# A change to a kernel

A Trainium2 kernel in raw Bass. Each change is traced through the code before it is run; then its result is given, and at the end why.

## The inputs

From the reference program:

~~~python
kernel_name = 'mk_hybrid_d1_jaxref_r8_b0eea7'
~~~

The reference program's inputs, by name, type and shape:

~~~text
L0_attn_a_x: float32 [4, 1024, 128]
L0_attn_a_Wv: float32 [128, 256]
L0_attn_a_bv: float32 [256]
L0_attn_a_Wg: float32 [128, 256]
L0_attn_a_bg: float32 [256]
L0_attn_a_Win: float32 [128, 128]
L0_attn_a_bin_: float32 [128]
L0_attn_a_Wout: float32 [256, 128]
L0_attn_a_bout: float32 [128]
L0_attn_a_g_qq: float32 [128]
L0_attn_a_b_qq: float32 [128]
L0_attn_a_g_qk: float32 [128]
L0_attn_a_b_qk: float32 [128]
L0_attn_a_g_lq: float32 [128]
L0_attn_a_b_lq: float32 [128]
L0_attn_a_g_lk: float32 [128]
L0_attn_a_b_lk: float32 [128]
L0_attn_b_q_w: float32 [16, 64, 128]
L0_attn_b_q_b: float32 [16, 1, 64]
L0_attn_b_k_w: float32 [16, 64, 128]
L0_attn_b_k_b: float32 [16, 1, 64]
L0_attn_b_v_w: float32 [16, 64, 128]
L0_attn_b_v_b: float32 [16, 1, 64]
L0_attn_b_l_w: float32 [128, 1024]
L0_attn_b_l_b: float32 [1, 128]
L0_ffn_Wr: float32 [128, 8]
L0_ffn_W1: float32 [8, 128, 512]
L0_ffn_b1: float32 [8, 512]
L0_ffn_W2: float32 [8, 512, 128]
L0_ffn_b2: float32 [8, 128]
~~~

## The kernel

This version passes the check below. Parts that the changes do not touch are left out, as marked.

~~~python
from contextlib import ExitStack
import concourse.bass as bass
from concourse import mybir
F32 = mybir.dt.float32
F32R = mybir.dt.float32r
BF16 = mybir.dt.bfloat16
U32 = mybir.dt.uint32
I32 = mybir.dt.int32
ALU = mybir.AluOpType
ACT = mybir.ActivationFunctionType
X_AXIS = mybir.AxisListType.X
P = 128
B = 4
S = 1024
T = S // P
HALF = 512
GROUP = 32
INNER = 256
EH = INNER // P
E = 8
CAP = int(S / E * 1.25)
HID = 512
HC = HID // P
SLOTS = E * CAP
ST = SLOTS // P
HEADS = 16
HD = 64
PAIRS = HEADS // 2
EPS = 1e-5
NEWTON = 3
SKIPPED = float(4 * B * SLOTS)
WQ, WK, WV, BQ, BK, BV, WCOLS = 0, P, 2 * P, 3 * P, 3 * P + 1, 3 * P + 2, 4 * P + 2
def bass_hybrid(nc, x, wv, bv, wg, win, wout, bout, cols_a, wr, w1, b1, w2, b2, wqkv, bqk, bvv, wl, bl, out):
    with ExitStack() as keep:
        def sb(name, shape, dt=F32, stack=keep):
            return stack.enter_context(nc.sbuf_tensor(name, shape, dt))
        def sem(name):
            return keep.enter_context(nc.semaphore(name))
        bank = keep.enter_context(nc.psum_tensor("bank", [P, 8, HALF], F32))
        xres = sb("xres", [P, B * T, P])
        xhat = sb("xhat", [P, T, P])
        xhat_r = sb("xhat_r", [P, T, P])
        xT = sb("xT", [P, S])
        xT_r = sb("xT_r", [P, S])
        ident = sb("ident", [P, P])
        stats = sb("stats", [P, 2 * T, 6])
# ... lines 47 to 57 left out
        before = sb("before", [P, P], BF16)
        ones = sb("ones", [P, P], BF16)
        rev = sb("rev", [P, E])
        rowbase = sb("rowbase", [P, B, E])
        bl_sb = sb("bl_sb", [P, P])
        bout_sb = sb("bout_sb", [P, P])
        xslots = nc.dram_tensor("xslots", [B * SLOTS, P], F32, kind="Internal").ap()
        yslots = nc.dram_tensor("yslots", [B * SLOTS, P], F32, kind="Internal").ap()
        load_x0 = sem("load_x0")
        load_x = sem("load_x")
        load_a = sem("load_a")
        load_f = sem("load_f")
        load_c = sem("load_c")
        consts = sem("consts")
        pool_step = sem("pool_step")
        dve_step = sem("dve_step")
        zeroed = sem("zeroed")
        ln_xhat = sem("ln_xhat")
        ln_tr = sem("ln_tr")
        ln_xT = sem("ln_xT")
        a_xproj, a_gproj, a_vproj, a_lktr = sem("a_xproj"), sem("a_gproj"), sem("a_vproj"), sem("a_lktr")
        a_sq, a_sl, a_kv, a_o, a_out = sem("a_sq"), sem("a_sl"), sem("a_kv"), sem("a_o"), sem("a_out")
        a_xs, a_gs, a_v, a_lkt, a_usq = sem("a_xs"), sem("a_gs"), sem("a_v"), sem("a_lkt"), sem("a_usq")
        a_feat, a_vbias, a_u, a_at = sem("a_feat"), sem("a_vbias"), sem("a_u"), sem("a_at")
# ... lines 82 to 86 left out
        c_stage = [sem("c_stage0"), sem("c_stage1")]
        c_proj, c_hi, c_pev, c_dup = (sem(n) for n in ("c_proj", "c_hi", "c_pev", "c_dup"))
        c_qk, c_max, c_exp, c_vs, c_av = (sem(n) for n in ("c_qk", "c_max", "c_exp", "c_vs", "c_av"))
        c_ctx, c_out, c_res = sem("c_ctx"), sem("c_out"), sem("c_res")
        stored = sem("stored")
        scaled = sem("scaled")
        waits = sem("waits")
        def hold(engine, s, value):
            engine.wait_ge(s, value)
            engine.sem_inc(waits, 1)
# ... lines 97 to 99 left out
            def wait(self):
                self.engine.wait_ge(self.sem, self.n)
            def done(self, ins):
                self.n = self.n + 1
                ins.then_inc(self.sem, 1)
            def then(self, ins):
                self.done(ins)
                self.wait()
        per_row = {
            ln_xhat: T, ln_tr: T, ln_xT: 2,
            a_xproj: 2, a_gproj: 4, a_vproj: T, a_lktr: T, a_sq: T, a_sl: T, a_kv: T - 1, a_o: 2 * T, a_out: T,
            a_xs: 2, a_gs: 4, a_v: 4, a_lkt: 2, a_usq: 2, a_feat: 4, a_vbias: 4, a_u: 2, a_at: 2, a_state: T - 1,
            a_gated: 4, a_res: 2,
# ... lines 113 to 115 left out
            c_qk: 2 * T * PAIRS, c_max: 2 * T * PAIRS, c_exp: 2 * T * PAIRS, c_vs: T * PAIRS, c_av: T * PAIRS,
            c_ctx: 2 * PAIRS, c_out: 2 * PAIRS, c_res: 2 * PAIRS,
        }
        def norms_vector(v, step, norms, m=None):
            def row_tile(b, t):
                return xres[:, bass.ds(b * T + t, 1), :].rearrange("p a c -> p (a c)")
            w = len(norms) * T
            for i, (n, b, xh) in enumerate(norms):
                for t in range(T):
                    step.done(nc.vector.bn_stats(stats[:, i * T + t, :], row_tile(b, t)))
            hold(v, dve_step, step.n)
            for t in range(w):
                ins = nc.vector.bn_aggr(meanvar[:, t, :], stats[:, t, :])
            step.then(ins)
            y, z = rstd[:, 0:w], newton[:, 0:w]
            step.then(nc.vector.tensor_scalar(varp[:, 0:w], meanvar[:, 0:w, 1], EPS, None, ALU.add))
            step.done(nc.vector.tensor_scalar(half_var[:, 0:w], varp[:, 0:w], -0.5, None, ALU.mult))
            step.then(nc.vector.tensor_scalar(z.bitcast(I32), varp[:, 0:w].bitcast(I32), 1, None, ALU.arith_shift_right))
            step.then(nc.vector.tensor_tensor(y.bitcast(I32), magic[:, 0:w], z.bitcast(I32), ALU.subtract))
            for _ in range(NEWTON):
                step.then(nc.vector.tensor_tensor(z, y, y, ALU.mult))
                step.then(nc.vector.tensor_tensor(z, z, half_var[:, 0:w], ALU.mult))
                step.then(nc.vector.scalar_tensor_tensor(out=y, in0=z, scalar=1.5, in1=y, op0=ALU.add, op1=ALU.mult))
            if m is not None:
                hold(v, f_ld, 16 * m)
            for i, (n, b, xh) in enumerate(norms):
                if not (isinstance(n, int) and n == 1):
                    v.wait_ge(ln_tr, (n - 1) * T)
                for t in range(T):
                    c = i * T + t
                    nc.vector.tensor_scalar(xh[:, t, :], row_tile(b, t), meanvar[:, c, 0:1], rstd[:, c:c + 1],
                                            ALU.subtract, ALU.mult).then_inc(ln_xhat, 1)
        def bias_vector(v, step, n, b, bias):
            xb = xres[:, bass.ds(b * T, T), :]
            v.wait_ge(ln_xhat, (n + 1) * T)
            step.done(nc.vector.tensor_tensor(xb, xb, bias[:].unsqueeze(1).to_broadcast([P, T, P]), ALU.add))
        def ln_tensor(pe, n, xh, bk):
            for t in range(T):
                pe.wait_ge(ln_xhat, n * T + t + 1)
                nc.tensor.transpose(bank[:, bk + t // 4, (t % 4) * P:(t % 4 + 1) * P], xh[:, t, :], ident[:]).then_inc(ln_tr, 1)
        def ln_scalar(a, n, dst, bk):
            for h in range(2):
                a.wait_ge(ln_tr, n * T + 4 * (h + 1))
                nc.scalar.activation(dst[:, h * HALF:(h + 1) * HALF], bank[:, bk + h, :], ACT.Copy).then_inc(ln_xT, 1)
        def cols(i, n=P):
            return slice(i * n, (i + 1) * n)
# ... lines 162 to 180 left out
        hT = sb("hT", [P, 2, HC, CAP], stack=stage_f)
        yT = sb("yT", [P, SLOTS], stack=stage_f)
        yg = sb("yg", [P, 2, T, P], stack=stage_f)
        LN_ROUTE, LN_MAIN = 0, 5
        TR = [(2, 0, 4), (3, 4, 8), (4, 8, ST)]
        def over_e(t):
            return t.unsqueeze(2).to_broadcast([P, T, E])
# ... lines 188 to 247 left out
            def beside(e):
                if e == 3:
                    positions(pe, m)
# ... lines 251 to 253 left out
        def probs_scalar(a, m):
            a.wait_ge(f_sub, m + 1)
            nc.scalar.activation(ex[:], lg[:], ACT.Exp).then_inc(f_exp, 1)
        def behind_scalar(a, m, n, with_experts):
            def beside(e):
                if e == 3:
                    ln_scalar(a, n, xT_r, LN_ROUTE)
                if e == 5:
                    probs_scalar(a, m)
            if with_experts:
                experts_scalar(a, m - 1, beside)
            else:
                for e in (3, 5):
                    beside(e)
            ln_scalar(a, n + 1, xT, LN_MAIN)
        def last_behind_scalar(a, m, n):
            ln_scalar(a, n, xT_r, LN_ROUTE)
            probs_scalar(a, m)
            experts_scalar(a, m - 1, lambda e: None)
# ... lines 273 to 336 left out
        ROUTE_STEPS = 4 + 5 + 1 + 5 + 3 + 4 + 3
        def norm_steps(rows):
            return rows * T + 5 + 3 * NEWTON
# ... lines 340 to 371 left out
        def load_slots(sp, m, b):
            hold(sp, f_st, 16 * m)
            hold(sp, f_sc, 256 * m)
            sp.dma_start(slots_sb[:], xslots[bass.ds(b * SLOTS, SLOTS), :].rearrange("(i p) c -> p i c", p=P)).then_inc(f_ld, 16)
        def store_slots(sp, m, b):
            hold(sp, f_ys, 3 * (m + 1))
            sp.dma_start(yslots[bass.ds(b * SLOTS, SLOTS), :].rearrange("(i p) c -> p i c", p=P), slots_sb[:]).then_inc(f_st, 16)
        stage_a = ExitStack()
        wv_sb = sb("wv_sb", [P, INNER], stack=stage_a)
        wg_sb = sb("wg_sb", [P, INNER], stack=stage_a)
        win_sb = sb("win_sb", [P, P], stack=stage_a)
        wout_sb = sb("wout_sb", [P, EH, P], stack=stage_a)
        bv_sb = sb("bv_sb", [P, INNER], stack=stage_a)
        ca = sb("ca", [P, 11], stack=stage_a)
        m_quad = sb("m_quad", [P, P], stack=stage_a)
        m_lin = sb("m_lin", [P, P], stack=stage_a)
        base = sb("base", [P, S], stack=stage_a)
        qqT, qkT, lqT, lkT = (sb(n, [P, S], stack=stage_a) for n in ("qqT", "qkT", "lqT", "lkT"))
        gateT = sb("gateT", [P, EH, S], stack=stage_a)
        vpre = sb("vpre", [P, T, INNER], stack=stage_a)
        vact = sb("vact", [P, T, INNER], stack=stage_a)
        lk = sb("lk", [P, T, P], stack=stage_a)
        relu_m = sb("relu_m", [P, S], stack=stage_a)
        relu_sq = sb("relu_sq", [P, S], stack=stage_a)
        lin_m = sb("lin_m", [P, S], stack=stage_a)
        attnT = sb("attnT", [P, S], stack=stage_a)
        state = sb("state", [P, T, INNER], stack=stage_a)
        gatedT = sb("gatedT", [P, EH, S], stack=stage_a)
        KV_BANK = [2, 2, 3, 3, 4, 4, 5]
        def a_tensor(pe, r, n):
            if not (isinstance(r, int) and r <= 2):
                pe.wait_ge(f_ys, 3 * (r - 1))
            for h in range(2):
                pe.wait_ge(ln_xT, 2 * n + h + 1)
                nc.tensor.matmul(bank[:, 2 + h, :], win_sb[:], xT[:, cols(h, HALF)], start=True, stop=True).then_inc(a_xproj, 1)
            pe.wait_ge(ln_xT, 2 * n + 2)
            for e in range(EH):
                for h in range(2):
                    nc.tensor.matmul(bank[:, 4 + 2 * e + h, :], wg_sb[:, cols(e)], xT[:, cols(h, HALF)],
                                     start=True, stop=True).then_inc(a_gproj, 1)
            pe.wait_ge(f_idx, r)
            for t in range(T):
                if t == 4:
                    pe.wait_ge(a_xs, 2 * r + 2)
                nc.tensor.matmul(bank[:, t // 2, cols(t % 2, INNER)], xT[:, cols(t)], wv_sb[:],
                                 start=True, stop=True).then_inc(a_vproj, 1)
            pe.wait_ge(a_gs, 4 * r + 2)
            pe.wait_ge(a_feat, 4 * r + 1)
            for t in range(T):
# ... lines 421 to 446 left out
            pe.wait_ge(a_gated, 4 * r + 4)
            for t in range(T):
                for e in range(EH):
                    ins = nc.tensor.matmul(bank[:, 2 + t // 4, cols(t % 4)], gatedT[:, e, cols(t)], wout_sb[:, e, :],
                                           start=(e == 0), stop=(e == EH - 1))
                ins.then_inc(a_out, 1)
            pe.wait_ge(a_res, 2 * r + 2)
        def a_scalar(a, r):
            for h in range(2):
                a.wait_ge(a_xproj, 2 * r + h + 1)
                nc.scalar.activation(base[:, cols(h, HALF)], bank[:, 2 + h, :], ACT.Silu, bias=ca[:, 2:3]).then_inc(a_xs, 1)
            for e in range(EH):
                for h in range(2):
                    a.wait_ge(a_gproj, 4 * r + 2 * e + h + 1)
                    nc.scalar.activation(gateT[:, e, cols(h, HALF)], bank[:, 4 + 2 * e + h, :], ACT.Silu,
                                         bias=ca[:, e:e + 1]).then_inc(a_gs, 1)
            for k in range(4):
                a.wait_ge(a_vbias, 4 * r + k + 1)
                nc.scalar.activation(vact[:, 2 * k:2 * k + 2, :], vpre[:, 2 * k:2 * k + 2, :], ACT.Silu).then_inc(a_v, 1)
            for h in range(2):
                a.wait_ge(a_lktr, T * r + 4 * (h + 1))
                nc.scalar.activation(lk[:, 4 * h:4 * h + 4, :], bank[:, 4 + h, :].rearrange("p (t c) -> p t c", c=P),
                                     ACT.Copy).then_inc(a_lkt, 1)
            for h in range(2):
                a.wait_ge(a_u, 2 * r + h + 1)
                nc.scalar.activation(relu_sq[:, cols(h, HALF)], relu_m[:, cols(h, HALF)], ACT.Square).then_inc(a_usq, 1)
        def a_vector(v, step, r, n, b):
            bias_vector(v, step, n, b, bout_sb)
            v.wait_ge(a_xs, 2 * r + 2)
            for dst, c in ((lkT, 9), (qkT, 5), (qqT, 3), (lqT, 7)):
                nc.vector.tensor_scalar(dst[:], base[:], ca[:, c:c + 1], ca[:, c + 1:c + 2], ALU.mult, ALU.add).then_inc(a_feat, 1)
            for k in range(4):
                v.wait_ge(a_vproj, T * r + 2 * (k + 1))
                nc.vector.tensor_tensor(vpre[:, 2 * k:2 * k + 2, :], bank[:, k, :].rearrange("p (t c) -> p t c", c=INNER),
                                        bv_sb[:].unsqueeze(1).to_broadcast([P, 2, INNER]), ALU.add).then_inc(a_vbias, 1)
            for h in range(2):
                v.wait_ge(a_sq, T * r + 4 * (h + 1))
# ... lines 484 to 487 left out
            for h in range(2):
                v.wait_ge(a_sl, T * r + 4 * (h + 1))
                step.done(nc.vector.tensor_tensor(
                    lin_m[:, cols(h, HALF)].rearrange("p (t c) -> p t c", c=P),
                    bank[:, h, :].rearrange("p (t c) -> p t c", c=P),
                    m_lin[:].unsqueeze(1).to_broadcast([P, 4, P]), ALU.mult))
            step.wait()
            for h in range(2):
                v.wait_ge(a_usq, 2 * r + h + 1)
                nc.vector.tensor_tensor(attnT[:, cols(h, HALF)], relu_sq[:, cols(h, HALF)], lin_m[:, cols(h, HALF)],
                                        ALU.add).then_inc(a_at, 1)
            for t in range(1, T):
                v.wait_ge(a_kv, 7 * r + min(t + t % 2, T - 1))
# ... lines 501 to 506 left out
            for e in range(EH):
                for h in range(2):
                    v.wait_ge(a_o, 2 * T * r + T * e + 4 * (h + 1))
                    nc.vector.tensor_tensor(gatedT[:, e, cols(h, HALF)], bank[:, (6 if e == 0 else 0) + h, :],
                                            gateT[:, e, cols(h, HALF)], ALU.mult).then_inc(a_gated, 1)
            for h in range(2):
                v.wait_ge(a_out, T * r + 4 * (h + 1))
                xr = xres[:, bass.ds(b * T + 4 * h, 4), :]
                nc.vector.tensor_tensor(xr, bank[:, 2 + h, :].rearrange("p (t c) -> p t c", c=P), xr, ALU.add).then_inc(a_res, 1)
            hold(v, a_res, 2 * r + 2)
        stage_a.close()
        stage_c = ExitStack()
        wall = sb("wall", [P, PAIRS, WCOLS], stack=stage_c)
        wl_sb = sb("wl_sb", [P, PAIRS, P], stack=stage_c)
        ws = [sb(f"ws{i}", [P, WCOLS], stack=stage_c) for i in range(2)]
        qst = [[sb(f"q{i}{h}", [P, 2, S], F32R, stack=stage_c) for h in range(2)] for i in range(2)]
        kst = [[sb(f"k{i}{h}", [P, S], F32R, stack=stage_c) for h in range(2)] for i in range(2)]
        vst = [sb(f"v{i}", [P, T, P], stack=stage_c) for i in range(2)]
# ... lines 525 to 530 left out
        SC = [(0, 1), (2, 3)]
        CX = (4, 5)
        PJ = (6, 7)
        FIRST_PJ = (7, 2, 3, 4, 6, 5)
        SPAN = 2 * T
        def rows(h):
            return slice(h * HD, (h + 1) * HD)
        def project(pe, par, pi, k, bk):
            w = ws[par]
            if k == 0:
                pe.wait_ge(c_stage[par], 8 * (pi - par + 2))
            if k < 4:
                ins = nc.tensor.matmul(bank[:, bk, :], w[:, (WQ if k < 2 else WK):(WQ if k < 2 else WK) + P],
                                       xT[:, cols(k % 2, HALF)], start=True, stop=True)
            else:
                for t in range(4):
                    ins = nc.tensor.matmul(bank[:, bk, cols(t)], xT[:, cols(4 * (k - 4) + t)], w[:, WV:WV + P],
                                           start=True, stop=True)
            ins.then_inc(c_proj, 1)
        def out_tensor(pe, pi, pair_row, n, last):
            if n == 0:
                pe.wait_ge(c_ctx, 2 * (pi + 1))
# ... lines 553 to 566 left out
        def proj_hi(a, par, pr_i, k, bk):
            w = ws[par]
            a.wait_ge(c_proj, 6 * pr_i + k + 1)
            for h in range(2):
                r = rows(h)
                dst = qst[par][h][r, 0, cols(k % 2, HALF)] if k < 2 else kst[par][h][r, cols(k % 2, HALF)]
                bias = w[r, BQ:BQ + 1] if k < 2 else w[r, BK:BK + 1]
                nc.scalar.activation(dst, bank[r, bk, :], ACT.Identity, bias=bias).then_inc(c_hi, 1)
        def proj_lo(v, par, pr_i, k, bk):
            w = ws[par]
            if k >= 4:
                v.wait_ge(c_proj, 6 * pr_i + k + 1)
                nc.vector.tensor_tensor(vst[par][:, 4 * (k - 4):4 * (k - 3), :],
                                        bank[:, bk, :].rearrange("p (t c) -> p t c", c=P),
                                        w[:, BV:BV + P].unsqueeze(1).to_broadcast([P, 4, P]), ALU.add).then_inc(c_pev, 1)
                return
            for h in range(2):
                r, o = rows(h), rows(1 - h)
                v.wait_ge(c_hi, 8 * pr_i + 2 * k + h + 1)
                if k < 2:
                    hi, lo = qst[par][h][r, 0, cols(k, HALF)], qst[par][h][r, 1, cols(k, HALF)]
                    bias = w[r, BQ:BQ + 1]
                else:
                    hi, lo = kst[par][h][r, cols(k - 2, HALF)], kst[par][h][o, cols(k - 2, HALF)]
                    bias = w[r, BK:BK + 1]
                ins = nc.vector.scalar_tensor_tensor(out=lo, in0=bank[r, bk, :], scalar=bias, in1=hi.bitcast(F32),
                                                     op0=ALU.add, op1=ALU.subtract)
            ins.then_inc(c_pev, 1)
        def q_copy(sp, par, pr_i):
            hold(sp, c_pev, 6 * pr_i + 2)
# ... lines 597 to 600 left out
        def scores(pe, par, j, g, first=False):
# ... lines 602 to 620 left out
        def score_max(v, g, s):
            for h in range(2):
                v.wait_ge(c_qk, 2 * g + h + 1)
                nc.vector.tensor_reduce(nmx[:, 2 * s + h:2 * s + h + 1], bank[:, SC[h][0]:SC[h][0] + 2, :],
                                        mybir.AxisListType.XY, ALU.max, negate=True).then_inc(c_max, 1)
# ... lines 626 to 674 left out
        def c_body_vector(v, step, g0, pair0, b, first, last, m=None, b_comb=None):
# ... lines 676 to 689 left out
        MIDDLE = PAIRS // 2 - 2
        def c_tensor(pe, r, n):
            pe.wait_ge(ln_xT, 2 * n + 2)
            pe.wait_ge(f_ys, 3 * (r + B - 1))
            g0, p0 = PAIRS * T * r, PAIRS * r
            for k in range(6):
                project(pe, 0, p0, k, FIRST_PJ[k])
            pe.wait_ge(c_dup, 32 * (p0 + 1))
            pe.wait_ge(c_pev, 6 * p0 + 4)
            scores(pe, 0, 0, g0, first=True)
            pe.wait_ge(c_pev, 6 * p0 + 6)
# ... lines 701 to 718 left out
            ctx_evac(a, p0 + PAIRS - 1)
        def c_vector(v, step, r, n, b, b_comb):
            g0, p0 = PAIRS * T * r, PAIRS * r
            for k in range(6):
                proj_lo(v, 0, p0, k, FIRST_PJ[k])
            score_max(v, g0, 0)
            bias_vector(v, step, n, b, bl_sb)
# ... lines 726 to 737 left out
            hold(v, c_res, 2 * (p0 + PAIRS))
        def stage_pair(sp, pi, pair_row, par):
            hold(sp, c_pev, 6 * (pi - 1))
            sp.dma_start(ws[par][:], wall[:, bass.ds(pair_row, 1), :].rearrange("p a c -> p (a c)")).then_inc(c_stage[par], 16)
        def c_sync(sp, r, pair_loads, last):
            p0 = PAIRS * r
            q_copy(sp, 0, p0)
# ... lines 745 to 755 left out
        ITER_A = [0, 1]
        @block.sync
        def _(sp):
            xv = x.rearrange("(t p) c -> p t c", p=P)
            sp.dma_start(xres[:, 0:T, :], xv[:, 0:T, :]).then_inc(load_x0, 16)
            for dst, src in ((win_sb, win), (ca, cols_a), (wg_sb, wg), (wv_sb, wv)):
                sp.dma_start(dst[:], src).then_inc(load_a, 16)
            sp.dma_start(bout_sb[:], bout.partition_broadcast(P)).then_inc(load_a, 16)
            sp.dma_start(bv_sb[:], bv.partition_broadcast(P)).then_inc(load_a, 16)
            sp.dma_start(wout_sb[:], wout.rearrange("(e p) c -> p e c", p=P)).then_inc(load_a, 16)
            sp.dma_start(xres[:, T:, :], xv[:, T:, :]).then_inc(load_x, 16)
            sp.dma_start(wr_sb[:], wr).then_inc(load_f, 16)
            sp.dma_start(bl_sb[:], bl.partition_broadcast(P)).then_inc(load_f, 16)
            sp.dma_start(b1_sb[:], b1).then_inc(load_f, 16)
            sp.dma_start(b2_sb[:], b2).then_inc(load_f, 16)
            sp.wait_ge(zeroed, ZEROED)
            sp.dma_start(w1_sb[:], w1.rearrange("e p h -> p e h")).then_inc(load_f, 16)
            sp.dma_start(w2_sb[:], w2.rearrange("e (c p) n -> p e c n", p=P)).then_inc(load_f, 16)
            load_slots(sp, 1, 0)
            store_slots(sp, 1, 0)
            with sp.Fori(2, B) as b:
                load_slots(sp, b, b - 1)
                store_slots(sp, b, b - 1)
            sp.wait_ge(a_res, 2 * (B + 1))
            sp.dma_start(wall[:, :, 0:3 * P], wqkv).then_inc(load_c, 16)
            sp.dma_start(wall[:, :, BQ:BQ + 2], bqk).then_inc(load_c, 16)
            sp.dma_start(wall[:, :, BV:BV + P], bvv.partition_broadcast(P)).then_inc(load_c, 16)
            sp.dma_start(wl_sb[:], wl).then_inc(load_c, 16)
            sp.wait_ge(scaled, 1)
            for par in range(2):
                stage_pair(sp, PAIRS + par, par, par)
            with sp.Fori(0, B - 1) as b:
                c_sync(sp, b + 1, lambda: load_slots(sp, B + b, (b + B - 1) % B), False)
                store_slots(sp, B + b, (b + B - 1) % B)
            c_sync(sp, B, lambda: load_slots(sp, 2 * B - 1, B - 2), True)
            store_slots(sp, 2 * B - 1, B - 2)
            load_slots(sp, 2 * B, B - 1)
            for b in range(B):
                if b == B - 2:
                    store_slots(sp, 2 * B, B - 1)
                sp.wait_ge(f_comb, 2 * T * (B + b + 2))
                sp.dma_start(out[b * S:(b + 1) * S, :].rearrange("(t p) c -> p t c", p=P),
                             xres[:, b * T:(b + 1) * T, :]).then_inc(stored, 16)
            sp.wait_ge(stored, 16 * B)
# ... lines 800 to 846 left out
        def _(a):
            a.wait_ge(consts, 1)
            a.wait_ge(load_a, 112)
            ln_scalar(a, 1, xT, LN_MAIN)
            for k in ITER_A:
                a_scalar(a, k + 1)
                if k == 1:
                    a.wait_ge(load_f, 96)
                behind_scalar(a, k + 1, 2 * k + 2, k > 0)
            with a.Fori(2, B) as b:
                a_scalar(a, b + 1)
                behind_scalar(a, b + 1, 2 * b + 2, True)
            with a.Fori(0, B - 1) as b:
                c_scalar(a, b + 1)
                behind_scalar(a, B + b + 1, 2 * (B + b) + 2, True)
            c_scalar(a, B)
            last_behind_scalar(a, 2 * B, 4 * B)
            experts_scalar(a, 2 * B, lambda e: None)
        @block.vector
        def _(v):
            v.wait_ge(consts, 1)
            v.wait_ge(load_x0, 16)
            v.wait_ge(load_a, 112)
            step = Steps(v, dve_step)
            norms_vector(v, step, [(1, 0, xhat)])
            for k in ITER_A:
                a_vector(v, step, k + 1, 2 * k + 1, k)
                if k == 0:
                    v.wait_ge(load_x, 16)
                    v.wait_ge(zeroed, ZEROED)
                norms_vector(v, step, [(2 * k + 2, k, xhat_r), (2 * k + 3, k + 1, xhat)], k + 1)
                route_vector(v, step, k + 1, k)
            begin, per = step.n, norm_steps(2) + 3 + ROUTE_STEPS + 1
            with v.Fori(2, B) as b:
                step.n = begin + (b - 2) * per
                a_vector(v, step, b + 1, 2 * b + 1, b)
                combine_vector(v, step, b - 1, b - 2)
                norms_vector(v, step, [(2 * b + 2, b, xhat_r), (2 * b + 3, (b + 1) % B, xhat)], b + 1)
                route_vector(v, step, b + 1, b)
            step.n = begin + (B - 2) * per
            v.wait_ge(load_c, 64)
            step.done(nc.vector.tensor_scalar(wall[:, :, WQ:WQ + P], wall[:, :, WQ:WQ + P], HD ** -0.5, None, ALU.mult))
            nc.vector.tensor_scalar(wall[:, :, BQ:BQ + 1], wall[:, :, BQ:BQ + 1], HD ** -0.5, None, ALU.mult).then_inc(scaled, 1)
            begin, per = step.n, norm_steps(2) + 1 + PAIRS * T + ROUTE_STEPS + 1
            with v.Fori(0, B - 1) as b:
                step.n = begin + b * per
                c_vector(v, step, b + 1, 2 * (B + b) + 1, b, (b + 2) % B)
                norms_vector(v, step, [(2 * (B + b) + 2, b, xhat_r), (2 * (B + b) + 3, b + 1, xhat)], B + b + 1)
                route_vector(v, step, B + b + 1, b)
            step.n = begin + (B - 1) * per
            c_vector(v, step, B, 4 * B - 1, B - 1, 1)
            norms_vector(v, step, [(4 * B, B - 1, xhat_r)], 2 * B)
            route_vector(v, step, 2 * B, B - 1)
            combine_vector(v, step, 2 * B - 1, B - 2)
            combine_vector(v, step, 2 * B, B - 1)
        @block.tensor
        def _(pe):
            pe.wait_ge(consts, 1)
            pe.wait_ge(load_a, 112)
            ln_tensor(pe, 1, xhat, LN_MAIN)
            for k in ITER_A:
                a_tensor(pe, k + 1, 2 * k + 1)
                if k == 0:
                    pe.wait_ge(load_f, 96)
                behind_tensor(pe, k + 1, 2 * k + 2, k > 0)
            with pe.Fori(2, B) as b:
                a_tensor(pe, b + 1, 2 * b + 1)
                behind_tensor(pe, b + 1, 2 * b + 2, True)
            with pe.Fori(0, B - 1) as b:
                c_tensor(pe, b + 1, 2 * (B + b) + 1)
                behind_tensor(pe, B + b + 1, 2 * (B + b) + 2, True)
            c_tensor(pe, B, 4 * B - 1)
            last_behind_tensor(pe, 2 * B, 4 * B)
            experts_tensor(pe, 2 * B, lambda e: None)
ZEROED = 2 * 16 * (B * ST // T)
def kernel(**inputs):
# ... lines 923 to 929 left out
    cols_a = np.stack([*attn("bg").reshape(EH, P), attn("bin_")] +
                      [attn(n) for n in ("g_qq", "b_qq", "g_qk", "b_qk", "g_lq", "b_lq", "g_lk", "b_lk")], axis=1)
    wqkv = np.stack([get(f"attn_b_{c}_w").reshape(PAIRS, P, P).transpose(2, 0, 1) for c in "qkv"], axis=2).reshape(P, PAIRS, 3 * P)
    bqk = np.stack([get(f"attn_b_{c}_b").reshape(PAIRS, P).T for c in "qk"], axis=2)
# ... lines 934 to 942 left out
    args = {n: nc.dram_tensor("in_" + n, a.shape, mybir.dt.from_np(a.dtype), kind="ExternalInput").ap() for n, a in arrays.items()}
    result = nc.dram_tensor("out_x", (B * S, P), F32, kind="ExternalOutput").ap()
# ... lines 945 to 948 left out
~~~

## The check

Each version is built for the chip and then run in the instruction-level simulator with its race detector on. The run must end, and the outputs must be finite and agree with the reference within bounds. A version can fail by a data race, a semaphore race, a deadlock, NaN or inf, wrong values, a read of memory that it has not written, or a refusal by the build. The simulator fills memory that was never written with NaN and refuses most reads of bytes that still belong to an earlier tile.

## Change 1, to the kernel above

~~~diff
--- before.py
+++ after.py
@@ -29,7 +29,7 @@
 EPS = 1e-5
 NEWTON = 3
 SKIPPED = float(4 * B * SLOTS)
-WQ, WK, WV, BQ, BK, BV, WCOLS = 0, P, 2 * P, 3 * P, 3 * P + 1, 3 * P + 2, 4 * P + 2
+WQ, WK, WV, LO, BQ, BK, BV, WCOLS = 0, P, 2 * P, 3 * P, 6 * P, 6 * P + 1, 6 * P + 2, 7 * P + 2
 def bass_hybrid(nc, x, wv, bv, wg, win, wout, bout, cols_a, wr, w1, b1, w2, b2, wqkv, bqk, bvv, wl, bl, out):
     with ExitStack() as keep:
         def sb(name, shape, dt=F32, stack=keep):
@@ -40,7 +40,8 @@
         xres = sb("xres", [P, B * T, P])
         xhat = sb("xhat", [P, T, P])
         xhat_r = sb("xhat_r", [P, T, P])
-        xT = sb("xT", [P, S])
+        xT_hi = sb("xT_hi", [P, S], F32R)
+        xT_lo = sb("xT_lo", [P, S], F32R)
         xT_r = sb("xT_r", [P, S])
         ident = sb("ident", [P, P])
         stats = sb("stats", [P, 2 * T, 6])
@@ -61,13 +62,18 @@
         rowbase = sb("rowbase", [P, B, E])
         bl_sb = sb("bl_sb", [P, P])
         bout_sb = sb("bout_sb", [P, P])
+        wl_sb = sb("wl_sb", [P, PAIRS, P])
         xslots = nc.dram_tensor("xslots", [B * SLOTS, P], F32, kind="Internal").ap()
+        wpairs = nc.dram_tensor("wpairs", [PAIRS * P, WCOLS], F32, kind="Internal").ap()
         yslots = nc.dram_tensor("yslots", [B * SLOTS, P], F32, kind="Internal").ap()
         load_x0 = sem("load_x0")
         load_x = sem("load_x")
         load_a = sem("load_a")
         load_f = sem("load_f")
-        load_c = sem("load_c")
+        load_w = [sem("load_w0"), sem("load_w1")]
+        a_split = sem("a_split")
+        w_split = sem("w_split")
+        w_stored = sem("w_stored")
         consts = sem("consts")
         pool_step = sem("pool_step")
         dve_step = sem("dve_step")
@@ -75,6 +81,7 @@
         ln_xhat = sem("ln_xhat")
         ln_tr = sem("ln_tr")
         ln_xT = sem("ln_xT")
+        ln_lo = sem("ln_lo")
         a_xproj, a_gproj, a_vproj, a_lktr = sem("a_xproj"), sem("a_gproj"), sem("a_vproj"), sem("a_lktr")
         a_sq, a_sl, a_kv, a_o, a_out = sem("a_sq"), sem("a_sl"), sem("a_kv"), sem("a_o"), sem("a_out")
         a_xs, a_gs, a_v, a_lkt, a_usq = sem("a_xs"), sem("a_gs"), sem("a_v"), sem("a_lkt"), sem("a_usq")
@@ -89,7 +96,6 @@
         c_qk, c_max, c_exp, c_vs, c_av = (sem(n) for n in ("c_qk", "c_max", "c_exp", "c_vs", "c_av"))
         c_ctx, c_out, c_res = sem("c_ctx"), sem("c_out"), sem("c_res")
         stored = sem("stored")
-        scaled = sem("scaled")
         waits = sem("waits")
         def hold(engine, s, value):
             engine.wait_ge(s, value)
@@ -106,7 +112,7 @@
                 self.done(ins)
                 self.wait()
         per_row = {
-            ln_xhat: T, ln_tr: T, ln_xT: 2,
+            ln_xhat: T, ln_tr: T, ln_xT: 2, ln_lo: 2,
             a_xproj: 2, a_gproj: 4, a_vproj: T, a_lktr: T, a_sq: T, a_sl: T, a_kv: T - 1, a_o: 2 * T, a_out: T,
             a_xs: 2, a_gs: 4, a_v: 4, a_lkt: 2, a_usq: 2, a_feat: 4, a_vbias: 4, a_u: 2, a_at: 2, a_state: T - 1,
             a_gated: 4, a_res: 2,
@@ -116,6 +122,7 @@
             c_qk: 2 * T * PAIRS, c_max: 2 * T * PAIRS, c_exp: 2 * T * PAIRS, c_vs: T * PAIRS, c_av: T * PAIRS,
             c_ctx: 2 * PAIRS, c_out: 2 * PAIRS, c_res: 2 * PAIRS,
         }
+        LN_ROUTE, LN_MAIN = 0, 5
         def norms_vector(v, step, norms, m=None):
             def row_tile(b, t):
                 return xres[:, bass.ds(b * T + t, 1), :].rearrange("p a c -> p (a c)")
@@ -149,6 +156,12 @@
             xb = xres[:, bass.ds(b * T, T), :]
             v.wait_ge(ln_xhat, (n + 1) * T)
             step.done(nc.vector.tensor_tensor(xb, xb, bias[:].unsqueeze(1).to_broadcast([P, T, P]), ALU.add))
+        def xT_lo_vector(v, n):
+            for h in range(2):
+                v.wait_ge(ln_xT, 2 * n + h + 1)
+                c = slice(h * HALF, (h + 1) * HALF)
+                nc.vector.tensor_tensor(xT_lo[:, c], bank[:, LN_MAIN + h, :], xT_hi[:, c].bitcast(F32),
+                                        ALU.subtract).then_inc(ln_lo, 1)
         def ln_tensor(pe, n, xh, bk):
             for t in range(T):
                 pe.wait_ge(ln_xhat, n * T + t + 1)
@@ -181,7 +194,6 @@
         hT = sb("hT", [P, 2, HC, CAP], stack=stage_f)
         yT = sb("yT", [P, SLOTS], stack=stage_f)
         yg = sb("yg", [P, 2, T, P], stack=stage_f)
-        LN_ROUTE, LN_MAIN = 0, 5
         TR = [(2, 0, 4), (3, 4, 8), (4, 8, ST)]
         def over_e(t):
             return t.unsqueeze(2).to_broadcast([P, T, E])
@@ -265,7 +277,7 @@
             else:
                 for e in (3, 5):
                     beside(e)
-            ln_scalar(a, n + 1, xT, LN_MAIN)
+            ln_scalar(a, n + 1, xT_hi, LN_MAIN)
         def last_behind_scalar(a, m, n):
             ln_scalar(a, n, xT_r, LN_ROUTE)
             probs_scalar(a, m)
@@ -377,9 +389,11 @@
             hold(sp, f_ys, 3 * (m + 1))
             sp.dma_start(yslots[bass.ds(b * SLOTS, SLOTS), :].rearrange("(i p) c -> p i c", p=P), slots_sb[:]).then_inc(f_st, 16)
         stage_a = ExitStack()
-        wv_sb = sb("wv_sb", [P, INNER], stack=stage_a)
-        wg_sb = sb("wg_sb", [P, INNER], stack=stage_a)
-        win_sb = sb("win_sb", [P, P], stack=stage_a)
+        wa_sb = sb("wa_sb", [P, P + 2 * INNER], stack=stage_a)
+        wa_hi, wa_lo = (sb(n, [P, P + 2 * INNER], F32R, stack=stage_a) for n in ("wa_hi", "wa_lo"))
+        WG, WVA = P, P + INNER
+        w_raw = [sb(f"w_raw{i}", [P, 3 * P], stack=stage_a) for i in range(2)]
+        w_parts = [sb(f"w_parts{i}", [P, WCOLS], F32R, stack=stage_a) for i in range(2)]
         wout_sb = sb("wout_sb", [P, EH, P], stack=stage_a)
         bv_sb = sb("bv_sb", [P, INNER], stack=stage_a)
         ca = sb("ca", [P, 11], stack=stage_a)
@@ -388,33 +402,37 @@
         base = sb("base", [P, S], stack=stage_a)
         qqT, qkT, lqT, lkT = (sb(n, [P, S], stack=stage_a) for n in ("qqT", "qkT", "lqT", "lkT"))
         gateT = sb("gateT", [P, EH, S], stack=stage_a)
-        vpre = sb("vpre", [P, T, INNER], stack=stage_a)
         vact = sb("vact", [P, T, INNER], stack=stage_a)
         lk = sb("lk", [P, T, P], stack=stage_a)
         relu_m = sb("relu_m", [P, S], stack=stage_a)
-        relu_sq = sb("relu_sq", [P, S], stack=stage_a)
-        lin_m = sb("lin_m", [P, S], stack=stage_a)
         attnT = sb("attnT", [P, S], stack=stage_a)
         state = sb("state", [P, T, INNER], stack=stage_a)
-        gatedT = sb("gatedT", [P, EH, S], stack=stage_a)
         KV_BANK = [2, 2, 3, 3, 4, 4, 5]
         def a_tensor(pe, r, n):
             if not (isinstance(r, int) and r <= 2):
                 pe.wait_ge(f_ys, 3 * (r - 1))
             for h in range(2):
                 pe.wait_ge(ln_xT, 2 * n + h + 1)
-                nc.tensor.matmul(bank[:, 2 + h, :], win_sb[:], xT[:, cols(h, HALF)], start=True, stop=True).then_inc(a_xproj, 1)
-            pe.wait_ge(ln_xT, 2 * n + 2)
+                x_hi, x_lo, o = xT_hi[:, cols(h, HALF)], xT_lo[:, cols(h, HALF)], bank[:, 2 + h, :]
+                nc.tensor.matmul(o, wa_hi[:, 0:P], x_hi, start=True, stop=False)
+                nc.tensor.matmul(o, wa_lo[:, 0:P], x_hi, start=False, stop=False)
+                pe.wait_ge(ln_lo, 2 * n + h + 1)
+                nc.tensor.matmul(o, wa_hi[:, 0:P], x_lo, start=False, stop=True).then_inc(a_xproj, 1)
             for e in range(EH):
+                c = slice(WG + e * P, WG + (e + 1) * P)
                 for h in range(2):
-                    nc.tensor.matmul(bank[:, 4 + 2 * e + h, :], wg_sb[:, cols(e)], xT[:, cols(h, HALF)],
-                                     start=True, stop=True).then_inc(a_gproj, 1)
+                    x_hi, x_lo, o = xT_hi[:, cols(h, HALF)], xT_lo[:, cols(h, HALF)], bank[:, 4 + 2 * e + h, :]
+                    nc.tensor.matmul(o, wa_hi[:, c], x_hi, start=True, stop=False)
+                    nc.tensor.matmul(o, wa_lo[:, c], x_hi, start=False, stop=False)
+                    nc.tensor.matmul(o, wa_hi[:, c], x_lo, start=False, stop=True).then_inc(a_gproj, 1)
             pe.wait_ge(f_idx, r)
             for t in range(T):
                 if t == 4:
                     pe.wait_ge(a_xs, 2 * r + 2)
-                nc.tensor.matmul(bank[:, t // 2, cols(t % 2, INNER)], xT[:, cols(t)], wv_sb[:],
-                                 start=True, stop=True).then_inc(a_vproj, 1)
+                x_hi, x_lo, o = xT_hi[:, cols(t)], xT_lo[:, cols(t)], bank[:, t // 2, cols(t % 2, INNER)]
+                nc.tensor.matmul(o, x_hi, wa_hi[:, WVA:], start=True, stop=False)
+                nc.tensor.matmul(o, x_hi, wa_lo[:, WVA:], start=False, stop=False)
+                nc.tensor.matmul(o, x_lo, wa_hi[:, WVA:], start=False, stop=True).then_inc(a_vproj, 1)
             pe.wait_ge(a_gs, 4 * r + 2)
             pe.wait_ge(a_feat, 4 * r + 1)
             for t in range(T):
@@ -447,7 +465,7 @@
             pe.wait_ge(a_gated, 4 * r + 4)
             for t in range(T):
                 for e in range(EH):
-                    ins = nc.tensor.matmul(bank[:, 2 + t // 4, cols(t % 4)], gatedT[:, e, cols(t)], wout_sb[:, e, :],
+                    ins = nc.tensor.matmul(bank[:, 2 + t // 4, cols(t % 4)], gateT[:, e, cols(t)], wout_sb[:, e, :],
                                            start=(e == 0), stop=(e == EH - 1))
                 ins.then_inc(a_out, 1)
             pe.wait_ge(a_res, 2 * r + 2)
@@ -462,22 +480,44 @@
                                          bias=ca[:, e:e + 1]).then_inc(a_gs, 1)
             for k in range(4):
                 a.wait_ge(a_vbias, 4 * r + k + 1)
-                nc.scalar.activation(vact[:, 2 * k:2 * k + 2, :], vpre[:, 2 * k:2 * k + 2, :], ACT.Silu).then_inc(a_v, 1)
+                nc.scalar.activation(vact[:, 2 * k:2 * k + 2, :], vact[:, 2 * k:2 * k + 2, :], ACT.Silu).then_inc(a_v, 1)
             for h in range(2):
                 a.wait_ge(a_lktr, T * r + 4 * (h + 1))
                 nc.scalar.activation(lk[:, 4 * h:4 * h + 4, :], bank[:, 4 + h, :].rearrange("p (t c) -> p t c", c=P),
                                      ACT.Copy).then_inc(a_lkt, 1)
             for h in range(2):
                 a.wait_ge(a_u, 2 * r + h + 1)
-                nc.scalar.activation(relu_sq[:, cols(h, HALF)], relu_m[:, cols(h, HALF)], ACT.Square).then_inc(a_usq, 1)
+                nc.scalar.activation(relu_m[:, cols(h, HALF)], relu_m[:, cols(h, HALF)], ACT.Square).then_inc(a_usq, 1)
+        def split_vector(v, step, b):
+            for i in range(2):
+                v.wait_ge(load_w[i], 48 * (b + 1))
+                hi, lo = w_parts[i][:, 0:LO], w_parts[i][:, LO:2 * LO]
+                bq = w_parts[i][:, BQ:BQ + 1].bitcast(F32)
+                step.done(nc.vector.tensor_scalar(w_raw[i][:, WQ:WQ + P], w_raw[i][:, WQ:WQ + P], HD ** -0.5, None, ALU.mult))
+                step.then(nc.vector.tensor_scalar(bq, bq, HD ** -0.5, None, ALU.mult))
+                step.then(nc.vector.tensor_copy(hi, w_raw[i][:]))
+                nc.vector.tensor_tensor(lo, w_raw[i][:], hi.bitcast(F32), ALU.subtract).then_inc(w_split, 1)
+        def split_loads(sp, b):
+            for i in range(2):
+                biases, pair = w_parts[i][:, BQ:].bitcast(F32), 2 * b + i
+                sp.dma_start(w_raw[i][:], wqkv[:, pair, :]).then_inc(load_w[i], 16)
+                sp.dma_start(biases[:, 0:2], bqk[:, pair, :]).then_inc(load_w[i], 16)
+                sp.dma_start(biases[:, 2:], bvv[pair, :].partition_broadcast(P)).then_inc(load_w[i], 16)
+        def split_stores(sp, b):
+            for i in range(2):
+                pair = 2 * b + i
+                sp.wait_ge(w_split, pair + 1)
+                sp.dma_start(wpairs[pair * P:(pair + 1) * P, :], w_parts[i][:].bitcast(F32)).then_inc(w_stored, 16)
         def a_vector(v, step, r, n, b):
+            xT_lo_vector(v, n)
             bias_vector(v, step, n, b, bout_sb)
+            split_vector(v, step, b)
             v.wait_ge(a_xs, 2 * r + 2)
             for dst, c in ((lkT, 9), (qkT, 5), (qqT, 3), (lqT, 7)):
                 nc.vector.tensor_scalar(dst[:], base[:], ca[:, c:c + 1], ca[:, c + 1:c + 2], ALU.mult, ALU.add).then_inc(a_feat, 1)
             for k in range(4):
                 v.wait_ge(a_vproj, T * r + 2 * (k + 1))
-                nc.vector.tensor_tensor(vpre[:, 2 * k:2 * k + 2, :], bank[:, k, :].rearrange("p (t c) -> p t c", c=INNER),
+                nc.vector.tensor_tensor(vact[:, 2 * k:2 * k + 2, :], bank[:, k, :].rearrange("p (t c) -> p t c", c=INNER),
                                         bv_sb[:].unsqueeze(1).to_broadcast([P, 2, INNER]), ALU.add).then_inc(a_vbias, 1)
             for h in range(2):
                 v.wait_ge(a_sq, T * r + 4 * (h + 1))
@@ -488,13 +528,13 @@
             for h in range(2):
                 v.wait_ge(a_sl, T * r + 4 * (h + 1))
                 step.done(nc.vector.tensor_tensor(
-                    lin_m[:, cols(h, HALF)].rearrange("p (t c) -> p t c", c=P),
+                    attnT[:, cols(h, HALF)].rearrange("p (t c) -> p t c", c=P),
                     bank[:, h, :].rearrange("p (t c) -> p t c", c=P),
                     m_lin[:].unsqueeze(1).to_broadcast([P, 4, P]), ALU.mult))
             step.wait()
             for h in range(2):
                 v.wait_ge(a_usq, 2 * r + h + 1)
-                nc.vector.tensor_tensor(attnT[:, cols(h, HALF)], relu_sq[:, cols(h, HALF)], lin_m[:, cols(h, HALF)],
+                nc.vector.tensor_tensor(attnT[:, cols(h, HALF)], relu_m[:, cols(h, HALF)], attnT[:, cols(h, HALF)],
                                         ALU.add).then_inc(a_at, 1)
             for t in range(1, T):
                 v.wait_ge(a_kv, 7 * r + min(t + t % 2, T - 1))
@@ -507,7 +547,7 @@
             for e in range(EH):
                 for h in range(2):
                     v.wait_ge(a_o, 2 * T * r + T * e + 4 * (h + 1))
-                    nc.vector.tensor_tensor(gatedT[:, e, cols(h, HALF)], bank[:, (6 if e == 0 else 0) + h, :],
+                    nc.vector.tensor_tensor(gateT[:, e, cols(h, HALF)], bank[:, (6 if e == 0 else 0) + h, :],
                                             gateT[:, e, cols(h, HALF)], ALU.mult).then_inc(a_gated, 1)
             for h in range(2):
                 v.wait_ge(a_out, T * r + 4 * (h + 1))
@@ -516,9 +556,7 @@
             hold(v, a_res, 2 * r + 2)
         stage_a.close()
         stage_c = ExitStack()
-        wall = sb("wall", [P, PAIRS, WCOLS], stack=stage_c)
-        wl_sb = sb("wl_sb", [P, PAIRS, P], stack=stage_c)
-        ws = [sb(f"ws{i}", [P, WCOLS], stack=stage_c) for i in range(2)]
+        ws = [sb(f"ws{i}", [P, WCOLS], F32R, stack=stage_c) for i in range(2)]
         qst = [[sb(f"q{i}{h}", [P, 2, S], F32R, stack=stage_c) for h in range(2)] for i in range(2)]
         kst = [[sb(f"k{i}{h}", [P, S], F32R, stack=stage_c) for h in range(2)] for i in range(2)]
         vst = [sb(f"v{i}", [P, T, P], stack=stage_c) for i in range(2)]
@@ -535,17 +573,23 @@
         SPAN = 2 * T
         def rows(h):
             return slice(h * HD, (h + 1) * HD)
-        def project(pe, par, pi, k, bk):
+        def project(pe, par, pi, k, bk, n=None):
             w = ws[par]
             if k == 0:
                 pe.wait_ge(c_stage[par], 8 * (pi - par + 2))
             if k < 4:
-                ins = nc.tensor.matmul(bank[:, bk, :], w[:, (WQ if k < 2 else WK):(WQ if k < 2 else WK) + P],
-                                       xT[:, cols(k % 2, HALF)], start=True, stop=True)
+                c, x_hi, x_lo = WQ if k < 2 else WK, xT_hi[:, cols(k % 2, HALF)], xT_lo[:, cols(k % 2, HALF)]
+                nc.tensor.matmul(bank[:, bk, :], w[:, c:c + P], x_hi, start=True, stop=False)
+                nc.tensor.matmul(bank[:, bk, :], w[:, LO + c:LO + c + P], x_hi, start=False, stop=False)
+                if n is not None and k < 2:
+                    pe.wait_ge(ln_lo, 2 * n + k + 1)
+                ins = nc.tensor.matmul(bank[:, bk, :], w[:, c:c + P], x_lo, start=False, stop=True)
             else:
                 for t in range(4):
-                    ins = nc.tensor.matmul(bank[:, bk, cols(t)], xT[:, cols(4 * (k - 4) + t)], w[:, WV:WV + P],
-                                           start=True, stop=True)
+                    x_hi, x_lo = xT_hi[:, cols(4 * (k - 4) + t)], xT_lo[:, cols(4 * (k - 4) + t)]
+                    nc.tensor.matmul(bank[:, bk, cols(t)], x_hi, w[:, WV:WV + P], start=True, stop=False)
+                    nc.tensor.matmul(bank[:, bk, cols(t)], x_hi, w[:, LO + WV:LO + WV + P], start=False, stop=False)
+                    ins = nc.tensor.matmul(bank[:, bk, cols(t)], x_lo, w[:, WV:WV + P], start=False, stop=True)
             ins.then_inc(c_proj, 1)
         def out_tensor(pe, pi, pair_row, n, last):
             if n == 0:
@@ -570,7 +614,7 @@
             for h in range(2):
                 r = rows(h)
                 dst = qst[par][h][r, 0, cols(k % 2, HALF)] if k < 2 else kst[par][h][r, cols(k % 2, HALF)]
-                bias = w[r, BQ:BQ + 1] if k < 2 else w[r, BK:BK + 1]
+                bias = (w[r, BQ:BQ + 1] if k < 2 else w[r, BK:BK + 1]).bitcast(F32)
                 nc.scalar.activation(dst, bank[r, bk, :], ACT.Identity, bias=bias).then_inc(c_hi, 1)
         def proj_lo(v, par, pr_i, k, bk):
             w = ws[par]
@@ -578,17 +622,17 @@
                 v.wait_ge(c_proj, 6 * pr_i + k + 1)
                 nc.vector.tensor_tensor(vst[par][:, 4 * (k - 4):4 * (k - 3), :],
                                         bank[:, bk, :].rearrange("p (t c) -> p t c", c=P),
-                                        w[:, BV:BV + P].unsqueeze(1).to_broadcast([P, 4, P]), ALU.add).then_inc(c_pev, 1)
+                                        w[:, BV:BV + P].bitcast(F32).unsqueeze(1).to_broadcast([P, 4, P]), ALU.add).then_inc(c_pev, 1)
                 return
             for h in range(2):
                 r, o = rows(h), rows(1 - h)
                 v.wait_ge(c_hi, 8 * pr_i + 2 * k + h + 1)
                 if k < 2:
                     hi, lo = qst[par][h][r, 0, cols(k, HALF)], qst[par][h][r, 1, cols(k, HALF)]
-                    bias = w[r, BQ:BQ + 1]
+                    bias = w[r, BQ:BQ + 1].bitcast(F32)
                 else:
                     hi, lo = kst[par][h][r, cols(k - 2, HALF)], kst[par][h][o, cols(k - 2, HALF)]
-                    bias = w[r, BK:BK + 1]
+                    bias = w[r, BK:BK + 1].bitcast(F32)
                 ins = nc.vector.scalar_tensor_tensor(out=lo, in0=bank[r, bk, :], scalar=bias, in1=hi.bitcast(F32),
                                                      op0=ALU.add, op1=ALU.subtract)
             ins.then_inc(c_pev, 1)
@@ -693,7 +737,7 @@
             pe.wait_ge(f_ys, 3 * (r + B - 1))
             g0, p0 = PAIRS * T * r, PAIRS * r
             for k in range(6):
-                project(pe, 0, p0, k, FIRST_PJ[k])
+                project(pe, 0, p0, k, FIRST_PJ[k], n)
             pe.wait_ge(c_dup, 32 * (p0 + 1))
             pe.wait_ge(c_pev, 6 * p0 + 4)
             scores(pe, 0, 0, g0, first=True)
@@ -719,6 +763,7 @@
             ctx_evac(a, p0 + PAIRS - 1)
         def c_vector(v, step, r, n, b, b_comb):
             g0, p0 = PAIRS * T * r, PAIRS * r
+            xT_lo_vector(v, n)
             for k in range(6):
                 proj_lo(v, 0, p0, k, FIRST_PJ[k])
             score_max(v, g0, 0)
@@ -738,7 +783,7 @@
             hold(v, c_res, 2 * (p0 + PAIRS))
         def stage_pair(sp, pi, pair_row, par):
             hold(sp, c_pev, 6 * (pi - 1))
-            sp.dma_start(ws[par][:], wall[:, bass.ds(pair_row, 1), :].rearrange("p a c -> p (a c)")).then_inc(c_stage[par], 16)
+            sp.dma_start(ws[par][:].bitcast(F32), wpairs[bass.ds(pair_row * P, P), :]).then_inc(c_stage[par], 16)
         def c_sync(sp, r, pair_loads, last):
             p0 = PAIRS * r
             q_copy(sp, 0, p0)
@@ -758,30 +803,31 @@
         def _(sp):
             xv = x.rearrange("(t p) c -> p t c", p=P)
             sp.dma_start(xres[:, 0:T, :], xv[:, 0:T, :]).then_inc(load_x0, 16)
-            for dst, src in ((win_sb, win), (ca, cols_a), (wg_sb, wg), (wv_sb, wv)):
-                sp.dma_start(dst[:], src).then_inc(load_a, 16)
+            for dst, src in ((wa_sb[:, 0:P], win), (wa_sb[:, WG:WVA], wg), (wa_sb[:, WVA:], wv), (ca[:], cols_a)):
+                sp.dma_start(dst, src).then_inc(load_a, 16)
             sp.dma_start(bout_sb[:], bout.partition_broadcast(P)).then_inc(load_a, 16)
             sp.dma_start(bv_sb[:], bv.partition_broadcast(P)).then_inc(load_a, 16)
             sp.dma_start(wout_sb[:], wout.rearrange("(e p) c -> p e c", p=P)).then_inc(load_a, 16)
             sp.dma_start(xres[:, T:, :], xv[:, T:, :]).then_inc(load_x, 16)
+            split_loads(sp, 0)
             sp.dma_start(wr_sb[:], wr).then_inc(load_f, 16)
             sp.dma_start(bl_sb[:], bl.partition_broadcast(P)).then_inc(load_f, 16)
             sp.dma_start(b1_sb[:], b1).then_inc(load_f, 16)
             sp.dma_start(b2_sb[:], b2).then_inc(load_f, 16)
+            sp.dma_start(wl_sb[:], wl).then_inc(load_f, 16)
             sp.wait_ge(zeroed, ZEROED)
             sp.dma_start(w1_sb[:], w1.rearrange("e p h -> p e h")).then_inc(load_f, 16)
             sp.dma_start(w2_sb[:], w2.rearrange("e (c p) n -> p e c n", p=P)).then_inc(load_f, 16)
-            load_slots(sp, 1, 0)
-            store_slots(sp, 1, 0)
-            with sp.Fori(2, B) as b:
-                load_slots(sp, b, b - 1)
-                store_slots(sp, b, b - 1)
+            for b in range(B):
+                split_stores(sp, b)
+                if b < B - 1:
+                    sp.wait_ge(w_stored, 32 * (b + 1))
+                    split_loads(sp, b + 1)
+                if b > 0:
+                    load_slots(sp, b, b - 1)
+                    store_slots(sp, b, b - 1)
             sp.wait_ge(a_res, 2 * (B + 1))
-            sp.dma_start(wall[:, :, 0:3 * P], wqkv).then_inc(load_c, 16)
-            sp.dma_start(wall[:, :, BQ:BQ + 2], bqk).then_inc(load_c, 16)
-            sp.dma_start(wall[:, :, BV:BV + P], bvv.partition_broadcast(P)).then_inc(load_c, 16)
-            sp.dma_start(wl_sb[:], wl).then_inc(load_c, 16)
-            sp.wait_ge(scaled, 1)
+            sp.wait_ge(w_stored, 16 * PAIRS)
             for par in range(2):
                 stage_pair(sp, PAIRS + par, par, par)
             with sp.Fori(0, B - 1) as b:
@@ -847,11 +893,11 @@
         def _(a):
             a.wait_ge(consts, 1)
             a.wait_ge(load_a, 112)
-            ln_scalar(a, 1, xT, LN_MAIN)
+            ln_scalar(a, 1, xT_hi, LN_MAIN)
             for k in ITER_A:
                 a_scalar(a, k + 1)
                 if k == 1:
-                    a.wait_ge(load_f, 96)
+                    a.wait_ge(load_f, 112)
                 behind_scalar(a, k + 1, 2 * k + 2, k > 0)
             with a.Fori(2, B) as b:
                 a_scalar(a, b + 1)
@@ -869,6 +915,8 @@
             v.wait_ge(load_a, 112)
             step = Steps(v, dve_step)
             norms_vector(v, step, [(1, 0, xhat)])
+            step.then(nc.vector.tensor_copy(wa_hi[:], wa_sb[:]))
+            nc.vector.tensor_tensor(wa_lo[:], wa_sb[:], wa_hi[:].bitcast(F32), ALU.subtract).then_inc(a_split, 1)
             for k in ITER_A:
                 a_vector(v, step, k + 1, 2 * k + 1, k)
                 if k == 0:
@@ -876,7 +924,7 @@
                     v.wait_ge(zeroed, ZEROED)
                 norms_vector(v, step, [(2 * k + 2, k, xhat_r), (2 * k + 3, k + 1, xhat)], k + 1)
                 route_vector(v, step, k + 1, k)
-            begin, per = step.n, norm_steps(2) + 3 + ROUTE_STEPS + 1
+            begin, per = step.n, norm_steps(2) + 3 + 6 + ROUTE_STEPS + 1
             with v.Fori(2, B) as b:
                 step.n = begin + (b - 2) * per
                 a_vector(v, step, b + 1, 2 * b + 1, b)
@@ -884,9 +932,6 @@
                 norms_vector(v, step, [(2 * b + 2, b, xhat_r), (2 * b + 3, (b + 1) % B, xhat)], b + 1)
                 route_vector(v, step, b + 1, b)
             step.n = begin + (B - 2) * per
-            v.wait_ge(load_c, 64)
-            step.done(nc.vector.tensor_scalar(wall[:, :, WQ:WQ + P], wall[:, :, WQ:WQ + P], HD ** -0.5, None, ALU.mult))
-            nc.vector.tensor_scalar(wall[:, :, BQ:BQ + 1], wall[:, :, BQ:BQ + 1], HD ** -0.5, None, ALU.mult).then_inc(scaled, 1)
             begin, per = step.n, norm_steps(2) + 1 + PAIRS * T + ROUTE_STEPS + 1
             with v.Fori(0, B - 1) as b:
                 step.n = begin + b * per
@@ -904,10 +949,11 @@
             pe.wait_ge(consts, 1)
             pe.wait_ge(load_a, 112)
             ln_tensor(pe, 1, xhat, LN_MAIN)
+            pe.wait_ge(a_split, 1)
             for k in ITER_A:
                 a_tensor(pe, k + 1, 2 * k + 1)
                 if k == 0:
-                    pe.wait_ge(load_f, 96)
+                    pe.wait_ge(load_f, 112)
                 behind_tensor(pe, k + 1, 2 * k + 2, k > 0)
             with pe.Fori(2, B) as b:
                 a_tensor(pe, b + 1, 2 * b + 1)
~~~

### Trace

1. The hunks in order.
- Column constants: `LO` added, `BQ`, `BK`, `BV` moved, `WCOLS` from 514 to 898.
- `xT` becomes `xT_hi` and `xT_lo`, both F32R `[P, S]`.
- `wl_sb` moves to `keep`; `wpairs` in DRAM is new.
- Semaphores: `load_c` and `scaled` go; `load_w[0..1]`, `a_split`, `w_split`, `w_stored`, `ln_lo` come; `per_row` gains `ln_lo: 2`.
- `LN_MAIN` is defined earlier; `xT_lo_vector` reads banks 5 and 6 and increments `ln_lo`.
- Stage A buffers: `wa_sb`, `wa_hi`, `wa_lo`, `w_raw`, `w_parts` come; `vpre`, `relu_sq`, `lin_m`, `gatedT` go, and their users work in place.
- `a_tensor` and `project` use three matmuls per product and wait on `ln_lo`.
- `split_vector`, `split_loads`, `split_stores` are new; the sync row loop becomes a Python loop.
- `load_f` waits go from 96 to 112; `per` gains 6.

2. Space. Stage A loses 2.5 + 8 + 4 + 4 + 8 = 26.5 KiB per partition and gains 2.5 + 5 + 3 + about 7 = 17.5 KiB; `keep` gains 4 (`xT_lo`) + 4 (`wl_sb`). The stage A total falls by about 1 KiB. Stage C loses `wall` and `wl_sb` (about 20 KiB), gains 3 KiB in `ws` and 8 in `keep`. No growth.

3. DMA dtypes. Does a DMA into an F32R tile cast? The Trainium skill says a float32r destination always casts and that a cast belongs to the GpSimd path. The new sync DMAs use `biases ... .bitcast(F32)`, `w_parts[i][:].bitcast(F32)` and `ws[par][:].bitcast(F32)`, so both sides are F32 and plain copies result. `w_raw` is F32.

4. First writers. `wa_hi` is written by `step.then(nc.vector.tensor_copy(wa_hi[:], wa_sb[:]))`, `wa_lo` by the next line, which increments `a_split`; tensor has `pe.wait_ge(a_split, 1)` before the first `a_tensor`. The vector waited for `load_a` 112, seven DMAs of 16: four in the loop, then `bout`, `bv`, `wout`. That agrees. `w_parts[i]` is filled in `0:LO` by `hi`, `LO:2*LO` by `lo`, and `BQ:` by DMA; 2*LO = 768 = `BQ`, so no hole remains before the store.

5. Weight splitting on sync. b = 0: `split_loads(sp, 0)` brings `load_w[i]` to 48, and `split_vector` waits 48*(0+1). `w_split` reaches 1 and 2; the stores wait for 1 and 2; then `w_stored` 32, then loads for b = 1. Is an early refill possible? The wait on 32 covers both stores in full, so it is not. b = 1: `split_vector` waits 96, `w_split` 3 and 4. b = 3: 192, then 7 and 8; `w_stored` ends at 128 = `16 * PAIRS`. Loads for pairs 0 to 7 are all made.

6. Does the new `split_stores(sp, 1)` in front of `load_slots(sp, 1, 0)` make a cycle? The slot load is needed by `hold(v, f_ld, 16 * m)` in the norms of k = 1 with m = 2 (f_ld is evidently preset by one row, as the first norms use m = 1 before any load). `split_vector` comes in `a_vector` of k = 1, ahead of those norms. It needs only loads already issued, so the order by itself does not block.

7. `dve_step`. `split_vector` adds one `done` and two `then` per i, so 6 per row; `per` becomes `... + 3 + 6 + ROUTE_STEPS + 1`. The two i's scale `bq` and `w_raw`, wait, copy, wait, subtract: each read-after-write is waited for. The removed `scaled` step precedes the C `begin = step.n`, so nothing there is stale.

8. In-place buffers. `vact` is written by vector (`a_vbias`), then read and written by scalar after `a.wait_ge(a_vbias, 4 * r + k + 1)`. `relu_m` is squared after `a_u`, then read after `a_usq`. `attnT` holds the linear part until `step.wait()`. `gateT` is multiplied in place, and the output matmuls wait for `a_gated` 4*r + 4; the next row's Silu needs `a_gproj`, which follows `pe.wait_ge(a_res, 2 * r + 2)`. Some reads of these buffers are in left-out lines of `a_tensor`; the printed ones are ordered.

9. Banks 5 and 6. `xT_lo_vector` reads `bank[:, LN_MAIN + h, :]` after `ln_xT`. The next writer of bank 5 is a gate projection, after the x projection of h = 1 has waited for `ln_lo`. x projections use banks 2 and 3. While scalar evacuates bank 6, vector may read bank 5, a different bank. In stage C, `FIRST_PJ` puts k = 0 and 1 in banks 7 and 2, and `ln_lo` is waited there before banks 6 and 5 are used. Order is sound wherever the waits can be met.

10. Can they be met? Producer: `.then_inc(ln_lo, 1)` for h = 0, 1, so 2 per call of `xT_lo_vector(v, n)`. Consumer: `pe.wait_ge(ln_lo, 2 * n + h + 1)` in `a_tensor`, with `n` from the call `a_tensor(pe, k + 1, 2 * k + 1)`. So n takes 1, 3, 5, 7.
The same formula serves `ln_xT`, whose producer `ln_scalar` is called for every n: `ln_scalar(a, n, xT_r, LN_ROUTE)` with n = 2 and `ln_scalar(a, n + 1, xT_hi, LN_MAIN)` with n = 3. `ln_xT` thus gains 2 per LN, 4 per row.
`xT_lo_vector` is called only in `a_vector` and `c_vector`, once per row. `ln_lo` is a new name, so unchanged left-out lines cannot name it; only a walk over `per_row` could touch it, and the lines that use `per_row` are left out.

11. Values by hand. The start value: `ln_xT` must be 3 and 4 at n = 1 after two increments, so `per_row` presets one row of 2; `ln_lo: 2` is then preset to 2.
- k = 0, n = 1: vector brings 2 to 3 and 4; tensor waits for 3 and 4. Met.
- Route LN n = 2: `ln_lo` stays at 4.
- k = 1, n = 3: vector calls `xT_lo_vector(v, 3)`, waiting `ln_xT` 7 and 8. `ln_xT` is 2 + 2 + 2 + 2 = 8 after n = 1, 2, 3, so it is met; `ln_lo` becomes 5, 6. Tensor waits for `2 * 3 + 0 + 1` = 7.
The value is 6. Who can add the seventh? Only the next `a_vector`, for b = 2.

12. Can vector reach b = 2? In `a_vector` of k = 1 it goes on to `v.wait_ge(a_xs, 2 * r + 2)` with r = 2, so 6. `a_xs` comes from scalar after `a.wait_ge(a_xproj, 2 * r + h + 1)`, and `a_xproj` is incremented by the very matmul behind tensor's wait for 7. `a_xs` stays at 4. Vector waits on scalar, scalar on tensor, tensor on vector. Without a preset the value would be lower still and k = 0 would already block. A preset larger by one row would not rescue later rows: demand grows by 4 per row, supply by 2.

13. Stage C for completeness. `project(pe, 0, p0, k, FIRST_PJ[k], n)` waits `2 * n + k + 1` with n = 9 and up, while supply by then would be 2 + 2*5 = 12 against 19. The same mismatch, never reached.

14. Weighing. Memory ordering, space, dtypes and the weight-split handshakes close on the printed lines. The `ln_lo` count does not: it is consumed by LN number and produced by row. The second row of stage A stalls on every schedule, with tensor at 7 against 6. The forecast is that the run stops in a hang before any output is compared. The remaining doubt is a build check on F32R operands that would speak first.

Verdict before the run: it deadlocks (chance of passing: 3 in 100).

### Result

The version deadlocked.

~~~text
DeadlockException: Deadlock detected!
simulate(): machine quiescent with 64 timeline(s) still parked — deadlock:
  core 0 I-103: parked on SemWait { wait: SyncWait { sync_type: semaphore, id: 152, ant_name: Some("f_ys"), wait_mode: sem_ge_imm, wait_value: Some(6), wait_reg: None }, receive_overhead_ns: 0 }
  core 0 I-3259: parked on SemWait { wait: SyncWait { sync_type: semaphore, id: 126, ant_name: Some("a_xs"), wait_mode: sem_ge_imm, wait_value: Some(6), wait_reg: None }, receive_overhead_ns: 7 }
  core 0 I-513: parked on SemWait { wait: SyncWait { sync_type: semaphore, id: 147, ant_name: Some("f_idx"), wait_mode: sem_ge_imm, wait_value: Some(3), wait_reg: None }, receive_overhead_ns: 8 }
[cut]
~~~

## Trying a fix

Steps 10 to 13 found this. The printed wait for `a_xs` 6 is vector's in row r = 2, as step 12 says; `f_ys` 6 and `f_idx` 3 also await later progress. Both `ln_lo` waits must count rows: 2 * r equals n + 1.

~~~diff
--- before.py
+++ after.py
@@ -417,5 +417,5 @@
                 nc.tensor.matmul(o, wa_hi[:, 0:P], x_hi, start=True, stop=False)
                 nc.tensor.matmul(o, wa_lo[:, 0:P], x_hi, start=False, stop=False)
-                pe.wait_ge(ln_lo, 2 * n + h + 1)
+                pe.wait_ge(ln_lo, n + h + 2)
                 nc.tensor.matmul(o, wa_hi[:, 0:P], x_lo, start=False, stop=True).then_inc(a_xproj, 1)
             for e in range(EH):
@@ -583,5 +583,5 @@
                 nc.tensor.matmul(bank[:, bk, :], w[:, LO + c:LO + c + P], x_hi, start=False, stop=False)
                 if n is not None and k < 2:
-                    pe.wait_ge(ln_lo, 2 * n + k + 1)
+                    pe.wait_ge(ln_lo, n + k + 2)
                 ins = nc.tensor.matmul(bank[:, bk, :], w[:, c:c + P], x_lo, start=False, stop=True)
             else:
~~~

With the likely preset of 2, n = 1, 3, 5, 7 wait for 3/4, 5/6, 7/8, 9/10; stage C at n = 9 to 15 waits for 11/12 up to 17/18. Each pair is exactly that row's supply, so the values remain exact guards for `xT_lo` and banks 5 and 6. No space or step count changes. The remaining risk is a fault in the weight handshake or stage C, which the stall hid. Chance of passing: 86 in 100.

The patched version passed the check.

The pass confirms that both waits can be met and that the split-weight handshakes complete; it was not run on a chip. This cures the fault and gives up nothing of the change. Neither hunk was tested alone, and the preset of 2 was inferred from left-out lines. "2 * r equals n + 1" is false in stage C: `c_tensor(pe, b + 1, 2 * (B + b) + 1)` makes n + 1 equal 2 * (B + r). In stage A, `2 * r + h + 1` would also serve.

## Why change 1 failed

The rule comes from the code: a wait must not exceed the semaphore's start value plus the increments that can precede it. Before the change tensor read `xT`, guarded by `ln_xT`, whose `ln_scalar` runs for route and main norms alike, so a formula in `n` fitted it. `xT_lo_vector` runs for main norms only. A chip would hang too, since the semaphore counts are the same there; not run.

The trace in hindsight. Steps 10 to 12 decided it, and they hold: supply per row against demand per layer norm, then the circle of tensor, vector and scalar. Tensor's wait for `ln_lo` is not in the printed part of the message; the count and the patch, which changes only the `ln_lo` waits, point to it. The pass of the patched version fits the preset of 2 that step 11 inferred from left-out lines. It also settles step 14's doubt about F32R operands at the build, and the split handshakes of steps 5 and 6 in the simulator. Step 13's mismatch in stage C was real by the count but hidden behind the stall, and the patch changes that wait too.

To carry over. When a new semaphore borrows a wait formula from an older one, count its increments per index step: here `ln_xT` advanced for every layer norm and `ln_lo` only for every second one, so the second row already stalled.
